# A change to a kernel

A Trainium2 kernel in raw Bass. Each change is traced through the code before it is run; then its result is given, and at the end why.

## The inputs

From the reference program:

~~~python
kernel_name = 'mk_metaformer_d4_conv_nchw96_r4_1760fa'
~~~

The reference program's inputs, by name, type and shape:

~~~text
x: float32 [16, 24, 56, 56]
L0_conv_w_qkv: float32 [24, 288]
L0_conv_pos_emb: float32 [169, 3]
L0_conv_w_out: float32 [96, 24]
L0_conv_b_out: float32 [24]
L0_ffn_W1: float32 [96, 24]
L0_ffn_b1: float32 [96]
L0_ffn_W2: float32 [24, 96]
L0_ffn_b2: float32 [24]
L1_conv_in_proj_w: float32 [96, 24]
L1_conv_conv2d_w: float32 [48, 1, 3, 3]
L1_conv_m_in_proj_w: float32 [96, 48]
L1_conv_m_conv1d_w: float32 [48, 1, 3]
L1_conv_m_conv1d_b: float32 [48]
L1_conv_m_x_proj_w: float32 [35, 48]
L1_conv_m_dt_proj_w: float32 [48, 3]
L1_conv_m_dt_proj_b: float32 [48]
L1_conv_m_A_log: float32 [48, 16]
L1_conv_m_D: float32 [48]
L1_conv_m_out_proj_w: float32 [48, 48]
L1_conv_out_proj_w: float32 [24, 48]
L1_ffn_W1: float32 [96, 24]
L1_ffn_b1: float32 [96]
L1_ffn_W2: float32 [24, 96]
L1_ffn_b2: float32 [24]
L2_conv_xw: float32 [64, 24]
L2_conv_xb: float32 [64]
L2_conv_bcw: float32 [128, 24]
L2_conv_bcb: float32 [128]
L2_conv_dw: float32 [64, 24]
L2_conv_db: float32 [64]
L2_conv_yw: float32 [64, 64]
L2_conv_yb: float32 [64]
L2_conv_mw: float32 [64, 256]
L2_conv_mb: float32 [64]
L2_conv_gw: float32 [64, 256]
L2_conv_gb: float32 [64]
L2_conv_ow: float32 [24, 64]
L2_conv_ob: float32 [24]
L2_ffn_W1: float32 [96, 24]
L2_ffn_b1: float32 [96]
L2_ffn_W2: float32 [24, 96]
L2_ffn_b2: float32 [24]
L3_conv_W_is: float32 [96, 24, 1, 3]
L3_conv_b_is: float32 [96]
L3_conv_W_ss: float32 [96, 24, 3]
L3_conv_b_ss: float32 [96]
L3_ffn_W1: float32 [96, 24]
L3_ffn_b1: float32 [96]
L3_ffn_W2: float32 [24, 96]
L3_ffn_b2: float32 [24]
~~~

## The kernel

This version passes the check below. Parts that the changes do not touch are left out, as marked.

~~~python
from contextlib import ExitStack
import numpy as np
import concourse.bass as bass
from concourse import mybir
F32 = mybir.dt.float32
BF16 = mybir.dt.bfloat16
F16 = mybir.dt.float16
E5M2 = mybir.dt.float8e5
U8 = mybir.dt.uint8
ALU = mybir.AluOpType
ACT = mybir.ActivationFunctionType
AX = mybir.AxisListType
P = 128
# ... lines 14 to 16 left out
PIXELS = SIDE * SIDE
# ... lines 18 to 28 left out
def reached(eng, sem, value):
    if isinstance(value, int) and value <= 0:
        return
    eng.wait_ge(sem, value)
# ... lines 33 to 37 left out
    def sbuf(self, name, shape, dt=F32):
        return self.ctx.enter_context(self.nc.sbuf_tensor(f"{self.tag}_{name}", shape, dt))
    def psum(self, name, shape, dt=F32):
        return self.ctx.enter_context(self.nc.psum_tensor(f"{self.tag}_{name}", shape, dt))
    def sem(self, name):
        handle = self.ctx.enter_context(self.nc.semaphore(f"{self.tag}_{name}"))
        self.numbers.append(handle.num)
        return handle
# ... lines 46 to 70 left out
        self.weights_in = buf.sem("weights_in")
        self.prepared = buf.sem("prepared")
UNROLL = 4
AHEAD = 6
def feed_forward_phase(nc, x, mixed_dram, normed_dram, out_dram, w, st, layer, by_image=False):
    with ExitStack() as ctx:
        buf = Buffers(nc, ctx, f"f{layer + 1}")
# ... lines 78 to 130 left out
        with nc.Block() as block:
# ... lines 132 to 177 left out
            def _(dve):
# ... lines 179 to 213 left out
                def add_mixed(c, turn, u):
                    dve.wait_ge(st.mixed_in[u], (turn + (layer * (CHUNKS // UNROLL) + 1)) * G * 16)
                    dve.tensor_tensor(x[:, bass.ds(c * N, N)], x[:, bass.ds(c * N, N)],
                                      mixed[u][:], ALU.add).then_inc(ff["added"], 1)
                def update(c):
                    dve.wait_ge(ff["biased"], c + 1 + fb)
                    dve.tensor_tensor(x[:, bass.ds(c * N, N)], x[:, bass.ds(c * N, N)],
                                       yb[:], ALU.add).then_inc(ff["updated"], 1)
                def add_bias(c):
                    dve.wait_ge(ff["summed16"], c + 1 + fb)
                    reached(dve, ff["updated"], c + fb)
                    dve.tensor_scalar(yb[:], y16[:], b2[:, 0:1], None,
                                      ALU.add).then_inc(ff["biased"], 1)
                def norm(c, turn, u):
# ... lines 228 to 230 left out
                    dve.tensor_tensor(staged[u % 2][:, :, 1:SIDE + 1],
# ... lines 232 to 234 left out
                                      ALU.mult).then_inc(ln["normed"], 1)
# ... lines 236 to 253 left out
            def _(act):
                load_exp_and_ln(nc)
                act.wait_ge(st.prepared, prep0 + preps)
                def square(s, name, base, c):
                    act.wait_ge(s["centred"], c + 1 + base)
                    act.activation(squares[name][:], xc[name][:, 0:N], ACT.Square
                                   ).then_inc(s["squared"], 1)
                def inverse_deviation(s, name, base, eps, reader, c):
                    act.wait_ge(s["varied"], c + 1 + base)
                    act.activation(logvar[name][:], var[name][:, 0:N], ACT.Ln,
                                   bias=eps[:, 0:1]).then_inc(s["logged"], 1)
# ... lines 265 to 273 left out
                def round_result(c):
                    act.wait_ge(ff["summed"], c + 1 + fb)
# ... lines 276 to 295 left out
            def _(pe):
# ... lines 297 to 304 left out
                def variance(s, name, base, c):
                    reached(pe, s["logged"], c + base)
                    pe.wait_ge(s["squared"], c + 1 + base)
# ... lines 308 to 318 left out
                def second_product(c, p):
# ... lines 320 to 327 left out
                    mm.then_inc(ff["summed"], 1)
                def front(c):
# ... lines 330 to 349 left out
def first_norm_phase(nc, x, normed_dram, w):
    with ExitStack() as ctx:
        buf = Buffers(nc, ctx, "n0")
# ... lines 353 to 361 left out
        weights_in, edges, prepared = (buf.sem(n) for n in ("weights_in", "edges", "prepared"))
# ... lines 363 to 365 left out
        centred, squared, varied, logged, scaled, done = (buf.sem(n) for n in (
# ... lines 367 to 369 left out
        with nc.Block() as block:
# ... lines 371 to 401 left out
            def _(dve):
# ... lines 403 to 409 left out
                for c in range(CHUNKS):
# ... lines 411 to 413 left out
                    dve.tensor_tensor(staged[p][:, :, 1:SIDE + 1],
                                      xc[p][:, 0:N].rearrange("c (r q) -> c r q", q=SIDE),
                                      rstd[p][:].rearrange("c (r q) -> c r q", q=SIDE),
                                      ALU.mult).then_inc(done, 1)
            @block.scalar
            def _(act):
                load_exp_and_ln(nc)
                act.wait_ge(prepared, 2 + RINGS)
                def square(c):
# ... lines 423 to 425 left out
                    act.activation(squares[p][:], xc[p][:, 0:N], ACT.Square).then_inc(squared, 1)
                def logarithm(c):
# ... lines 428 to 430 left out
                    act.activation(rstd[p][:], var[p][:, 0:N], ACT.Ln, bias=eps_c[:, 0:1]
                                   ).then_inc(logged, 1)
                def exponential(c):
                    p = c % RINGS
                    act.wait_ge(logged, c + 1)
                    act.activation(rstd[p][:], rstd[p][:], ACT.Exp, scale=-0.5).then_inc(scaled, 1)
# ... lines 437 to 444 left out
            def _(pe):
# ... lines 446 to 453 left out
                def variance(c):
                    p = c % RINGS
                    pe.wait_ge(squared, c + 1)
# ... lines 457 to 467 left out
        buf = Buffers(nc, ctx, "all")
# ... lines 469 to 484 left out
T = WIN * WIN
# ... lines 486 to 488 left out
HT = HEADS * T
def attention_phase(nc, w, x, normed, mixed):
    with ExitStack() as ctx:
        buf = Buffers(nc, ctx, "att")
# ... lines 493 to 519 left out
        weights_in = buf.sem("weights_in")
        set_up = buf.sem("set_up")
        folded = buf.sem("folded")
# ... lines 523 to 525 left out
        windowed, keyed, keys_sb, valued, vals_sb, scored, topped, shifted, exped, summed, \
            shared, normal, turned, pt_sb, pt2_sb, mixed_up, resulted = (
                buf.sem(n) for n in (
                    "windowed", "keyed", "keys_sb", "valued", "vals_sb", "scored", "topped",
                    "shifted", "exped", "summed", "shared", "normal", "turned", "pt_sb", "pt2_sb",
# ... lines 531 to 539 left out
        with nc.Block() as block:
# ... lines 541 to 561 left out
            def _(pool):
                pool.wait_ge(weights_in, 10 * 16)
                pool.wait_ge(set_up, 9)
                def windows(c, p, turn):
# ... lines 566 to 568 left out
                    pool.tensor_tensor(gate[:, 2:3], gate[:, 0:1], gate[:, 1:2], ALU.add
# ... lines 570 to 576 left out
                def normalize(c, p):
                    pool.wait_ge(shared, c + 1)
                    pool.tensor_tensor(prob[p][:, :, 0:T], prob[p][:, :, 0:T],
                                       share[p][:].unsqueeze(2).to_broadcast(
                                           [P, PAIRS * HEADS, T]), ALU.mult).then_inc(normal, 1)
# ... lines 582 to 591 left out
            def _(pe):
# ... lines 593 to 598 left out
                mm.then_inc(folded, 1)
# ... lines 600 to 613 left out
                def scores(c, p):
                    pe.wait_ge(keys_sb, c + 1)
                    reached(pe, shifted, c)
# ... lines 617 to 657 left out
            def _(act):
# ... lines 659 to 672 left out
                def exponentials(c, p):
                    act.wait_ge(shifted, c + 1)
# ... lines 675 to 696 left out
            def _(dve):
# ... lines 698 to 706 left out
                dve.wait_ge(folded, 1)
                dve.wait_ge(set_up, 8)
                dve.tensor_scalar(
                    mkeys[0:C, 0:96].rearrange("c (h k) -> c h k", h=HEADS)[:, :, 0:C],
                    ps_keys[0:C, 0:96].rearrange("c (h k) -> c h k", h=HEADS)[:, :, 0:C],
                    float(HEAD_DIM) ** -0.5, None, ALU.mult)
# ... lines 713 to 715 left out
                def subtract_maximum(c, p):
# ... lines 717 to 724 left out
                    ).then_inc(shifted, 1)
# ... lines 726 to 729 left out
                def sums(c, p):
                    dve.wait_ge(exped, c + 1)
                    dve.tensor_reduce(total[p][:], prob[p][:, :, 0:T], AX.X, ALU.add
                                      ).then_inc(summed, 1)
                    dve.wait_ge(summed, c + 1)
                    dve.reciprocal(share[p][:], total[p][:]).then_inc(shared, 1)
                def finish(c, p, n_left):
                    dve.wait_ge(mixed_up, c + 1)
                    reached(dve, left[p], n_left * 16)
                    dve.tensor_scalar(
                        result[p][:].rearrange("c r (w s) -> c w r s", w=WINS),
                        ps_out[0:C, 0:N].rearrange("c (w r s) -> c w r s", w=WINS, r=WIN),
                        b_out[:, 0:1], None, ALU.add).then_inc(resulted, 1)
# ... lines 743 to 753 left out
D = 2 * C
STATES = 16
DT_RANK = 3
SMALL = 2.0 ** -6
HALF = 64
MT = 8 * SIDE
STAGES = PIXELS // MT
DUOS = IMAGES // 2
ITEMS = STAGES * DUOS
DB = D // 8
PASSES = STAGES * DB
STEPS = PASSES * 8
TAP_N = 8 * PAD
TAPS_5, TAPS_4 = 5, 4
LEAD = 11
LAG = 10
FIRST, LAST = -LEAD, ITEMS + LAG + 1
def mamba_phase(nc, w, x, normed, mixed):
    with ExitStack() as ctx:
        buf = Buffers(nc, ctx, "mam")
# ... lines 774 to 788 left out
        ident = buf.sbuf("ident", [P, P])
        skips = buf.sbuf("skips", [P, DB, P])
        a_neg = buf.sbuf("a_neg", [P, DB * STATES])
# ... lines 792 to 799 stand in the diff
        zy = [buf.sbuf(f"zy{p}", [P, MT]) for p in range(2)]
        a = [buf.sbuf(f"a{p}", [P, 2, MT]) for p in range(3)]
        h = buf.sbuf("h", [P, 8, MT])
# ... lines 803 to 815 left out
        mag = buf.sbuf("mag", [P, MT])
        rv = buf.sbuf("rv", [P, MT])
        ex = buf.sbuf("ex", [P, MT])
        ln1 = buf.sbuf("ln1", [P, MT])
        es = buf.sbuf("es", [P, MT])
# ... lines 821 to 825 left out
        ps_a = buf.psum("ps_a", [P, BANK])
        ps_b = buf.psum("ps_b", [P, BANK])
        ps_c = buf.psum("ps_c", [P, BANK])
# ... lines 829 to 836 stand in the diff
        bc_in = [buf.sem(f"bc_in{g}") for g in range(4)]
        yg_in = [buf.sem(f"yg_in{p}") for p in range(2)]
        left = [buf.sem(f"left{p}") for p in range(2)]
        y_out = [buf.sem(f"y_out{p}") for p in range(2)]
        xm_out, zs_out, gs_out, bc_out, dt_out = (buf.sem(n) for n in (
            "xm_out", "zs_out", "gs_out", "bc_out", "dt_out"))
        (front_a, front_b, conved, zeed, dted, bced, mixed_out, finished, skipped,
         accumulated) = (buf.sem(n) for n in (
             "front_a", "front_b", "conved", "zeed", "dted", "bced", "mixed_out", "finished",
             "skipped", "accumulated"))
        (silu_a, silu_b, silu_m, silu_z, absed, relued, exped, excess, lned, bc_copied, yi_copied,
         squared, quads, taken, decays) = (buf.sem(n) for n in (
             "silu_a", "silu_b", "silu_m", "silu_z", "absed", "relued", "exped", "excess", "lned",
             "bc_copied", "yi_copied", "squared", "quads", "taken", "decays"))
        driven, scanned, u_made, zed, dts, saved = (buf.sem(n) for n in (
            "driven", "scanned", "u_made", "zed", "dts", "saved"))
        weighed, carried, clipped, sers, summed, gated = (buf.sem(n) for n in (
            "weighed", "carried", "clipped", "sers", "summed", "gated"))
        n_loads = 15
        n_prep = 12 + DB
        def item(i):
            return i if 0 <= i < ITEMS else None
        def done(i):
            return min(max(i, 0), ITEMS)
        def columns(stage):
            return slice(stage * MT, stage * MT + MT)
        with nc.Block() as block:
            @block.sync
            def _(sp):
# ... lines 866 to 875 left out
                def load_taps(m):
                    s, q = divmod(m, DUOS)
                    reached(sp, front_b, m - 1)
                    for i in range(2):
                        for tile, row, dy, dx, n in ((taps_5, 0, 0, 0, 3), (taps_5, 3, 1, 0, 2),
                                                     (taps_4, 0, 1, 2, 1), (taps_4, 1, 2, 0, 3)):
                            shifted = bass.AP(
# ... lines 883 to 885 left out
                            sp.dma_start(tile[m % 2][i][C * row:C * (row + n), :], shifted
# ... lines 887 to 896 left out
                def store_zs(m):
                    sp.wait_ge(silu_z, m + 1)
                    keep_rows(lambda s: zs_d[s], zs, m, zs_out)
                def store_dt(m):
                    sp.wait_ge(dts, m + 1)
                    keep_rows(lambda s: steps_d[s, :, :, 0, :], dt, m, dt_out)
                def store_gs(m):
                    sp.wait_ge(silu_b, m + 1)
                    sp.dma_start(gs_d[m], gs[:]).then_inc(gs_out, 16)
                def store_bc(m):
                    s, q = divmod(m, DUOS)
                    sp.wait_ge(bc_copied, m + 1)
                    sp.dma_start(bc_d[2 * q:2 * q + 2, s], bcs[:]).then_inc(bc_out, 16)
                def load_steps(p):
                    s, b = divmod(p, DB)
                    if b == 0:
                        sp.wait_ge(dt_out, 32 * DUOS * (s + 1))
                        sp.wait_ge(xm_out, 32 * DUOS * (s + 1))
                    reached(sp, decays, 16 * (p - 1))
# ... lines 916 to 950 left out
                def store_result(r):
                    s, q = divmod(r, DUOS)
                    sp.wait_ge(taken, r + 1)
# ... lines 954 to 958 left out
                for j in range(FIRST, LAST):
                    front, inner, r = item(j + LEAD), item(j + LEAD - 1), item(j - LAG)
                    previous, r_done = item(j + LEAD - 2), item(j - LAG - 1)
                    for k in range(6):
                        t = 6 * j + k
                        if t % 8 == 1 and 0 <= t // 8 + 1 < PASSES:
                            load_steps(t // 8 + 1)
                        if t % 8 == 4 and 0 <= t // 8 < PASSES:
# ... lines 967 to 969 left out
                        if t % 8 == 4 and 0 <= t // 8 - 1 < PASSES:
                            store_y(t // 8 - 1)
                        if k == 0 and item(j + LEAD + 1) is not None:
                            load_taps(j + LEAD + 1)
                        if k == 0 and previous is not None:
# ... lines 975 to 981 stand in the diff
                        if k == 5 and inner is not None:
                            store_xm(inner)
                            store_zs(inner)
                        if k == 5 and front is not None:
                            store_gs(front)
# ... lines 987 to 990 left out
            def _(pe):
                pe.wait_ge(weights_in, (n_loads + 2) * 16)
                pe.matmul(ps_u[0:D, 0:D], wx_dt[:], wdt[:], start=True, stop=True)
                pe.matmul(ps_u[HALF:HALF + D, 0:D], wx_dt[:], wdt[:], start=True, stop=True
                          ).then_inc(folded, 1)
                pe.wait_ge(prepared, n_prep)
                def project(m, i):
                    if i == 0:
                        pe.wait_ge(taps_in[m % 2], 128 * (m // 2 + 1))
                    ps = (ps_a, ps_b)[i]
                    for part, (tile, weights) in enumerate(((taps_5, win_5), (taps_4, win_4))):
                        rows = tile[m % 2][i][:].rearrange("c (r q) -> c r q", q=PAD)
                        mm = pe.matmul(ps[:, 0:MT], weights[:, i, :], rows[:, :, 0:SIDE],
                                       start=(part == 0), stop=(part == 1))
                    mm.then_inc((front_a, front_b)[i], 1)
                def convolve(m):
                    pe.wait_ge(silu_b, m + 1)
                    pe.wait_ge(carried, 2 * m + 2)
                    reached(pe, bc_copied, m)
                    for tap in range(3):
                        mm = pe.matmul(ps_c[:, 0:MT], win2[:, tap, :], xg[m % 2][:, tap:tap + MT],
                                       start=(tap == 0), stop=(tap == 2))
                    mm.then_inc(conved, 1)
                def project_z(m):
                    pe.wait_ge(silu_a, min(m + 2, ITEMS))
                    pe.matmul(ps_a[:, 0:MT], win_z[:], xg[m % 2][:, 2:2 + MT], start=True, stop=True
                              ).then_inc(zeed, 1)
                def project_dt(m):
                    pe.wait_ge(silu_m, m + 1)
                    pe.wait_ge(silu_b, min(m + 2, ITEMS))
# ... lines 1021 to 1025 left out
                def out_inner(r, m):
                    pe.wait_ge(yg_in[r % 2], 48 * (r // 2 + 1))
                    pe.wait_ge(silu_z, done(m + 1))
                    reached(pe, yi_copied, r)
                    pe.matmul(ps_a[:, 0:MT], w_mo[:], yt[r % 2][:], start=True, stop=True
                              ).then_inc(mixed_out, 1)
                def out_outer(r, m):
                    pe.wait_ge(gated, r + 1)
                    reached(pe, bc_copied, done(m))
                    reached(pe, taken, r)
# ... lines 1036 to 1046 left out
                        mm = pe.matmul(ps_y[p % 2][:, 0:MT], ident[:], hc[t % 2][:, i, :],
                                       start=False, stop=(t % 8 == 7 and i == 1))
                    mm.then_inc(accumulated, 1)
                for j in range(FIRST, LAST):
# ... lines 1051 to 1075 stand in the diff
                        if k == 4 and r is not None:
                            out_inner(r, j + LEAD - 1)
            @block.scalar
            def _(act):
# ... lines 1080 to 1087 stand in the diff
                    if i == 0:
                        reached(act, zeed, m - 1)
                        reached(act, gs_out, 16 * m)
                    ps = (ps_a, ps_b)[i]
# ... lines 1092 to 1094 left out
                    act.activation(gs[other, :], ps[other, 0:MT], ACT.Silu
                                   ).then_inc((silu_a, silu_b)[i], 1)
                def activate_inner(m):
# ... lines 1098 to 1100 left out
                    act.activation(xm[:], ps_c[:, 0:MT], ACT.Silu, bias=conv_b[:, 0:1]
                                   ).then_inc(silu_m, 1)
                def activate_z(m):
                    act.wait_ge(zeed, m + 1)
                    reached(act, zs_out, 32 * m)
                    act.activation(zs[:], ps_a[:, 0:MT], ACT.Silu).then_inc(silu_z, 1)
                def step_logs(m):
                    act.wait_ge(dted, m + 1)
                    act.activation(mag[:], ps_b[:, 0:MT], ACT.Abs, bias=dt_b[:, 0:1]
                                   ).then_inc(absed, 1)
                    reached(act, summed, m)
                    act.activation(rv[:], ps_b[:, 0:MT], ACT.Relu, bias=dt_b[:, 0:1]
                                   ).then_inc(relued, 1)
                    act.wait_ge(absed, m + 1)
                    reached(act, clipped, m)
                    act.activation(ex[:], mag[:], ACT.Exp, scale=-1.0).then_inc(exped, 1)
                    act.wait_ge(exped, m + 1)
# ... lines 1118 to 1124 stand in the diff
                    act.activation(bcs[:], ps_c[0:HALF, 0:MT], ACT.Copy).then_inc(bc_copied, 1)
                def quadratic(m):
                    act.wait_ge(clipped, m + 1)
                    reached(act, sers, m)
                    act.activation(quad[:], es[:], ACT.Square, bias=quad_b, scale=3.0 ** -0.5
                                   ).then_inc(squared, 1)
                    act.wait_ge(squared, m + 1)
                    act.activation(quad[:], quad[:], ACT.Identity, bias=quad_c).then_inc(quads, 1)
                def copy_inner(r):
                    act.wait_ge(mixed_out, r + 1)
                    reached(act, finished, r)
                    act.activation(yi[:], ps_a[:, 0:MT], ACT.Copy).then_inc(yi_copied, 1)
                def take_result(r):
                    act.wait_ge(finished, r + 1)
                    reached(act, left[r % 2], 32 * (r // 2))
                    act.activation(res[r % 2][:], ps_c[0:HALF, 0:MT], ACT.Copy).then_inc(taken, 1)
                def decay(t):
# ... lines 1142 to 1145 left out
                    for i in range(2):
                        at = p % DB * STATES + 2 * pair + i
                        act.activation(a[t % 3][:, i, :], ft[p % 2][:, 0, :], ACT.Exp,
                                       scale=a_neg[:, at:at + 1]).then_inc(decays, 1)
                def save(t):
                    p, pair = divmod(t, 8)
                    at = p % DB * STATES + 2 * pair - 2
                    row = (2 * t - 2) % 8
                    act.wait_ge(scanned, 2 * t + 2)
                    act.activation(kept[:, at:at + 4], h[:, row:row + 4, MT - 1], ACT.Copy
# ... lines 1156 to 1168 stand in the diff
                            if front is not None:
                                gate_image(front, 0)
                                gate_image(front, 1)
                            if inner is not None:
                                activate_inner(inner)
                                activate_z(inner)
                            load_exp_and_ln(nc)
                        if k == 4 and inner is not None:
                            step_logs(inner)
                        if k == 5 and inner is not None:
# ... lines 1179 to 1186 stand in the diff
                def made(ins):
                    n_made[0] += 1
# ... lines 1189 to 1198 stand in the diff
                dve.wait_ge(weights_in, (n_loads + 2) * 16)
                for weights, tap in ((win_5, bs[0:TAPS_5 * C, 0, 0:2 * P]),
                                     (win_4, bs[0:TAPS_4 * C, 1, 0:2 * P])):
                    flat = weights[:].rearrange("c i m -> c (i m)")
                    made(dve.tensor_tensor(flat, flat, tap, ALU.mult))
                made(dve.tensor_tensor(win2[:].rearrange("c t m -> c (t m)"),
                                       win2[:].rearrange("c t m -> c (t m)"), cs[:, 0, 0:384],
                                       ALU.mult))
                for b in range(DB):
                    made(dve.tensor_scalar(skips[:, b, :], ident[:], skip_col[:, b:b + 1], None,
# ... lines 1209 to 1216 stand in the diff
                made(dve.tensor_copy(w_dt[HALF:HALF + D, HALF:HALF + D],
                                     ps_u[HALF:HALF + D, 0:D]))
                dve.wait_ge(prepared, n_prep)
                def make_u(p):
                    dve.wait_ge(ft_in[p % 2], 16 * (p // 2 + 1))
                    reached(dve, driven, 16 * p)
                    dve.tensor_tensor(ps_u[:, 0:MT], ft[p % 2][:, 0, :], ft[p % 2][:, 1, :],
                                      ALU.mult).then_inc(u_made, 1)
                def drive(t, i):
                    p, pair = divmod(t, 8)
                    n = 2 * t + i
                    if pair == 0 and i == 0:
                        dve.wait_ge(u_made, p + 1)
                    if pair % 2 == 0 and i == 0:
                        dve.wait_ge(bc_in[pair // 2], 32 * (p // DB + 1))
                    reached(dve, scanned, n - 1)
                    dve.tensor_tensor(dbx[:, i, 0:MT], ps_u[:, 0:MT], bs[:, 2 * pair + i, :],
                                      ALU.mult).then_inc(driven, 1)
                def scan(t, i):
                    p, pair = divmod(t, 8)
                    n = 2 * t + i
                    at = p % DB * STATES + 2 * pair + i
                    dve.wait_ge(driven, n + 1)
                    if i == 0:
                        reached(dve, weighed, t - 3)
                        if t % 2 == 0:
                            reached(dve, saved, t // 2 - 1)
                    dve.wait_ge(decays, n + 1)
                    dve.tensor_tensor_scan(h[:, n % 8, :], a[t % 3][:, i, :], dbx[:, i, 0:MT],
                                           kept[:, at:at + 1], ALU.mult, ALU.add
                                           ).then_inc(scanned, 1)
                def times_z(p):
                    dve.wait_ge(accumulated, 8 * (p + 1))
# ... lines 1250 to 1277 stand in the diff
                def weigh(t):
                    p, pair = divmod(t, 8)
                    pool.wait_ge(scanned, 2 * t + 2)
                    reached(pool, accumulated, t - 1)
# ... lines 1282 to 1284 left out
                    pool.tensor_tensor(hc[t % 2][:], h[:, row:row + 2, :],
                                       cs[:, 2 * pair:2 * pair + 2, :], ALU.mult
                                       ).then_inc(weighed, 1)
                def carry(m):
                    q = m % DUOS
                    pool.wait_ge(silu_b, m + 1)
# ... lines 1291 to 1293 left out
                def clip(m):
                    pool.wait_ge(exped, m + 1)
                    reached(pool, dts, m)
                    pool.tensor_scalar(es[:], ex[:], SMALL, None, ALU.min).then_inc(clipped, 1)
# ... lines 1298 to 1323 stand in the diff
BY_ROW, FORWARD = (0, 2), (0, 1)
ORDER = (0, 2, 1, 3)
def four_scan_phase(nc, w, x, normed, mixed):
    with ExitStack() as ctx:
        buf = Buffers(nc, ctx, "scan")
# ... lines 1329 to 1346 left out
        drive = buf.sbuf("drive", [P, 2 * PIXELS])
# ... lines 1348 to 1359 left out
        weights_in, prepared, folded = (buf.sem(n) for n in ("weights_in", "prepared", "folded"))
# ... lines 1361 to 1366 left out
        U, DELTA, B_, C_ = range(4)
        counters = ((projected, 4), (sided, 4), (multiplied, 1), (fronted, 1), (turned, 6),
                    (scanned, DIRS), (weighed, DIRS), (merged, 1), (gated, 1), (outed, 1))
        def done(c, per_chunk=1):
            return (c + 3) * per_chunk
        def stages(eng, slot, tail):
            def stage(f, b, half):
                peeled = b is not None and isinstance(b, int) and b == 0
# ... lines 1375 to 1377 left out
                with eng.Fori(0, K // 2 - int(peeled)) as t:
                    for p in range(2):
                        slot(f, b, half, t + int(peeled), p, b is not None)
# ... lines 1381 to 1396 left out
        with nc.Block() as block:
# ... lines 1398 to 1420 left out
            def _(pe):
# ... lines 1422 to 1430 left out
                mm.then_inc(folded, 1)
# ... lines 1432 to 1437 left out
                def slot(f, b, half, t, p, has_tail):
                    if f is not None:
# ... lines 1440 to 1446 left out
                    if b is None:
# ... lines 1448 to 1460 left out
            def _(act):
                act.wait_ge(weights_in, 9 * 16)
                act.wait_ge(prepared, 2)
                def open_gate(c, p):
                    act.wait_ge(merged, done(c))
                    act.wait_ge(gated, done(c - 2))
                    act.activation(gate[p][:], ps_gate[:, 0:N], ACT.Sigmoid,
                                   bias=merge_b[:, 1:2]).then_inc(sigmoided, 1)
                def store(c, p, earlier):
                    act.wait_ge(outed, done(c))
                    reached(act, left[p], earlier * 32)
                    act.activation(result[p][:], ps_out[0:LAT, 0:N], ACT.Identity,
                                   bias=b_out[:, 0:1]).then_inc(resulted, 1)
# ... lines 1474 to 1480 left out
                def slot(f, b, half, t, p, has_tail):
                    if has_tail:
                        open_gate(b * K + (t * 2 + p) - 1, 1 - p)
                    if b is not None:
# ... lines 1485 to 1487 left out
                        for n in range(1, DIRS):
                            for i, tile in enumerate((decay, drive)):
# ... lines 1490 to 1496 left out
                    if f is not None:
# ... lines 1498 to 1504 left out
                        act.activation(us[p][:], ps_in[U][:, 0:N], ACT.Identity,
                                       bias=biases[:, U:U + 1]).then_inc(sided, 1)
                        act.wait_ge(projected, done(c - 1, 4) + 2)
                        act.activation(ring(decay, half)[:, at], ps_in[DELTA][:, 0:N],
                                       ACT.Sigmoid, bias=minus_db[:, 0:1], scale=-1.0
                                       ).then_inc(sided, 1)
                        act.activation(rest[p][:], ps_in[DELTA][:, 0:N], ACT.Sigmoid,
                                       bias=biases[:, DELTA:DELTA + 1]).then_inc(sided, 1)
                        act.wait_ge(projected, done(c, 4))
                        act.activation(ring(cs, half)[:, at], ps_in[C_][:, 0:N], ACT.Identity,
                                       bias=biases[:, C_:C_ + 1]).then_inc(sided, 1)
                stages(act, slot, tail)
            @block.vector
            def _(dve):
# ... lines 1519 to 1526 left out
                dve.wait_ge(folded, 1)
                dve.wait_ge(prepared, 1)
                dve.tensor_scalar(minus_db[:], biases[:, DELTA:DELTA + 1], -1.0, None, ALU.mult)
# ... lines 1530 to 1534 left out
                dve.tensor_tensor(merge_b[:, 0:1], merge_b[:, 0:1], ps_in[1][:, 0:1], ALU.add)
                dve.tensor_tensor(merge_b[:, 1:2], merge_b[:, 1:2], ps_in[2][:, 0:1], ALU.add
                                  ).then_inc(prepared, 1)
                dve.wait_ge(prepared, 2)
                def tail(c, p):
                    dve.wait_ge(sigmoided, c + 1)
                    dve.wait_ge(outed, done(c - 2))
                    dve.scalar_tensor_tensor(prod[p][:], ps_merged[:, 0:N], merge_b[:, 0:1],
                                             gate[p][:], ALU.add, ALU.mult).then_inc(gated, 1)
                def slot(f, b, half, t, p, has_tail):
                    if b is not None:
# ... lines 1546 to 1548 left out
                        dve.tensor_scalar(start[p][:].rearrange("p (o w) -> p o w", w=2),
                                          h[1 - p][:].rearrange("p (o w) n -> p o (w n)", w=2)
                                          [:, :, N - 1:N + 1],
                                          keep[:, bass.ds(t * 2 + p, 1)], None, ALU.mult
# ... lines 1553 to 1555 left out
                        for n, d in enumerate(ORDER):
                            if n == 0:
                                a = in_order(decay, 1 - half, d, t, p)
                                v = in_order(drive, 1 - half, d, t, p)
# ... lines 1560 to 1565 left out
                            dve.tensor_tensor_scan(out, a, v, start[p][:, n:n + 1],
                                                   ALU.mult, ALU.add).then_inc(scanned, 1)
                            if n == 0 and has_tail:
                                tail(c - 1, 1 - p)
                    if f is not None:
# ... lines 1571 to 1573 left out
                        dve.scalar_tensor_tensor(ub[p][:], ps_in[B_][:, 0:N],
                                                 biases[:, B_:B_ + 1], us[p][:], ALU.add,
                                                 ALU.mult).then_inc(multiplied, 1)
                        dve.wait_ge(multiplied, done(c))
                        dve.tensor_tensor(ring(drive, half)[:, bass.ds((t * 2 + p) * N, N)],
                                          ub[p][:], rest[p][:], ALU.mult).then_inc(fronted, 1)
                stages(dve, slot, tail)
            @block.gpsimd
            def _(pool):
                def slot(f, b, half, t, p, has_tail):
                    if b is None:
# ... lines 1585 to 1587 left out
                    for n, d in enumerate(ORDER):
# ... lines 1589 to 1595 left out
                        pool.tensor_tensor(out, hd, in_order(cs, 1 - half, d, t, p), ALU.mult
# ... lines 1597 to 1600 left out
def row_lstm_phase(nc, w, x, normed, mixed):
    with ExitStack() as ctx:
        buf = Buffers(nc, ctx, "lstm")
# ... lines 1604 to 1614 left out
        weights_in, zeroed, stored = (buf.sem(n) for n in ("weights_in", "zeroed", "stored"))
        summed, tanhed, sigmoided, kepts, addeds, cells, squasheds, hidden = (
            buf.sem(n) for n in ("summed", "tanhed", "sigmoided", "kepts", "addeds", "cells",
# ... lines 1618 to 1625 left out
        with nc.Block() as block:
# ... lines 1627 to 1647 left out
            def _(pe):
# ... lines 1649 to 1660 left out
                def row(y, p, last):
                    pe.wait_ge(hidden, y)
                    for q in range(GATES):
# ... lines 1664 to 1668 left out
                        if q != 1:
                            mm.then_inc(summed, 1)
# ... lines 1671 to 1675 left out
            def _(act):
                def row(y, p, last):
                    act.wait_ge(summed, y * 3 + 1)
# ... lines 1679 to 1681 left out
                    act.wait_ge(summed, y * 3 + 2)
# ... lines 1683 to 1685 left out
                    act.wait_ge(summed, y * 3 + 3)
# ... lines 1687 to 1695 left out
            def _(dve):
# ... lines 1697 to 1701 left out
                def row(y, p, last):
# ... lines 1703 to 1705 left out
                    dve.tensor_tensor(kept[p][:], gates[p][:, 0], cell[:], ALU.mult
                                      ).then_inc(kepts, 1)
                    dve.wait_ge(tanhed, y + 1)
                    dve.tensor_tensor(added[p][:], gates[p][:, 1], new[p][:], ALU.mult
# ... lines 1710 to 1712 left out
                    dve.tensor_tensor(cell[:], kept[p][:], added[p][:], ALU.add
# ... lines 1714 to 1716 left out
                    dve.tensor_tensor(
                        hs[:, :, bass.ds(y + 1, 1), 1:SIDE + 1].rearrange(
                            "c j o q -> c j (o q)"), gates[p][:, 2], squashed[p][:], ALU.mult
                    ).then_inc(hidden, 1)
                each_row(dve, row)
def laid_out(a):
# ... lines 1723 to 1747 left out
    bias = a["L0_conv_pos_emb"][index].transpose(0, 2, 1).reshape(T, 1, HT)
# ... lines 1749 to 1756 left out
def mamba_layout(a, w):
# ... lines 1758 to 1770 left out
    inner, conv1 = a["L1_conv_m_in_proj_w"], a["L1_conv_m_conv1d_w"].reshape(D, 3)
# ... lines 1772 to 1852 left out
~~~

## The check

Each version is built for the chip and then run in the instruction-level simulator with its race detector on. The run must end, and the outputs must be finite and agree with the reference within bounds. A version can fail by a data race, a semaphore race, a deadlock, NaN or inf, wrong values, a read of memory that it has not written, or a refusal by the build. The simulator fills memory that was never written with NaN and refuses most reads of bytes that still belong to an earlier tile. The race detector takes semaphore waits and drains, with what follows from them, as order. Queue order serves between TensorE's matmuls and transposes, except in the row-tile case below; on another engine it does not order a compute instruction's write after an earlier compute instruction's read, whatever the distance. It also counts as data races, when nothing orders them, two engines on one PSUM bank and 32-partition quadrant, reads included; two matmuls from different row tiles of one tiling mode into one bank and quadrant; and two Pool instructions in which different Q7 cores both read or both write the same 16 partitions, the cores being counted from each operand's start partition. A wait on an engine's compute instruction covers its earlier compute instructions. Most reads of SBUF or PSUM bytes last written under another tensor's name are refused, padding included.

## Change 1, to the kernel above

~~~diff
--- before.py
+++ after.py
@@ -792,8 +792,8 @@
         skip_col = buf.sbuf("skip_col", [P, DB])
         conv_b = buf.sbuf("conv_b", [P, 1])
         dt_b = buf.sbuf("dt_b", [P, 1])
-        consts = buf.sbuf("consts", [P, 6])
-        below, above, quad_b, quad_c, log_b, zero = (consts[:, i:i + 1] for i in range(6))
+        consts = buf.sbuf("consts", [P, 4])
+        below, quad_b, quad_c, one = (consts[:, i:i + 1] for i in range(4))
         bs = buf.sbuf("bs", [P, STATES, MT])
         cs = buf.sbuf("cs", [P, STATES, MT])
         ft = [buf.sbuf(f"ft{p}", [P, 2, MT]) for p in range(2)]
@@ -829,8 +829,8 @@
         ps_u = buf.psum("ps_u", [P, BANK])
         ps_y = [buf.psum(f"ps_y{p}", [P, BANK]) for p in range(2)]
         dbx = buf.psum("dbx", [P, 2, BANK])
-        (weights_in, folded, logged0, exp_a, prep, prepared) = (buf.sem(n) for n in (
-            "weights_in", "folded", "logged0", "exp_a", "prep", "prepared"))
+        (weights_in, folded, exp_a, prepared) = (buf.sem(n) for n in (
+            "weights_in", "folded", "exp_a", "prepared"))
         taps_in = [buf.sem(f"taps_in{p}") for p in range(2)]
         ft_in = [buf.sem(f"ft_in{p}") for p in range(2)]
         zy_in = [buf.sem(f"zy_in{p}") for p in range(2)]
@@ -975,7 +975,7 @@
                             store_bc(previous)
                         if k == 1 and item(j - LAG + 1) is not None:
                             load_gated(j - LAG + 1)
-                        if k == 3 and previous is not None:
+                        if k == 4 and previous is not None:
                             store_dt(previous)
                         if k == 3 and r_done is not None:
                             store_result(r_done)
@@ -1051,25 +1051,25 @@
                     front, inner, r = item(j + LEAD), item(j + LEAD - 1), item(j - LAG)
                     for k in range(6):
                         t = 6 * j + k - 1
-                        if k == 0 and front is not None:
-                            reached(pe, silu_a, front)
-                            reached(pe, silu_z, done(front - 1))
-                            reached(pe, yi_copied, done(j - LAG))
-                            project(front, 0)
-                        if k == 1 and front is not None:
-                            reached(pe, silu_b, front)
-                            reached(pe, relued, done(front - 1))
-                            project(front, 1)
+                        if k == 3 and inner is not None:
+                            reached(pe, taken, done(j - LAG))
+                            convolve(inner)
+                            project_z(inner)
                         if 0 <= t < STEPS:
                             if t % 8 == 0:
                                 skip(t // 8)
                             accumulate(t)
                         if k == 1 and item(j - LAG - 1) is not None:
                             out_outer(j - LAG - 1, j + LEAD - 1)
-                        if k == 3 and inner is not None:
-                            reached(pe, taken, done(j - LAG))
-                            convolve(inner)
-                            project_z(inner)
+                        if k == 1 and front is not None:
+                            reached(pe, silu_a, front)
+                            reached(pe, silu_z, done(front - 1))
+                            reached(pe, yi_copied, done(j - LAG))
+                            project(front, 0)
+                        if k == 2 and front is not None:
+                            reached(pe, silu_b, front)
+                            reached(pe, relued, done(front - 1))
+                            project(front, 1)
                         if k == 4 and inner is not None:
                             project_dt(inner)
                             project_bc(inner)
@@ -1080,8 +1080,6 @@
                 load_exp_and_ln(nc)
                 act.wait_ge(weights_in, (n_loads + 2) * 16)
                 act.activation(a_neg[:], a_neg[:], ACT.Exp).then_inc(exp_a, 1)
-                act.wait_ge(prep, 1)
-                act.activation(log_b, zero, ACT.Ln, bias=above).then_inc(logged0, 1)
                 act.wait_ge(prepared, n_prep)
                 def gate_image(m, i):
                     act.wait_ge((front_a, front_b)[i], m + 1)
@@ -1118,7 +1116,8 @@
                     act.activation(mag[:], ex[:], ACT.Relu, bias=below).then_inc(excess, 1)
                     act.wait_ge(excess, m + 1)
                     reached(act, dts, m)
-                    act.activation(ln1[:], mag[:], ACT.Ln, bias=above).then_inc(lned, 1)
+                    act.activation(ln1[:], mag[:], ACT.Ln, bias=one, scale=1.0 / (1.0 + SMALL)
+                                   ).then_inc(lned, 1)
                 def copy_bc(m):
                     act.wait_ge(bced, m + 1)
                     reached(act, bc_out, 16 * m)
@@ -1156,13 +1155,16 @@
                                    ).then_inc(saved, 1)
                 for j in range(FIRST, LAST):
                     front, inner, r = item(j + LEAD), item(j + LEAD - 1), item(j - LAG)
+                    previous = item(j + LEAD - 2)
                     for k in range(6):
                         t = 6 * j + k + 2
                         if 0 <= t < STEPS:
                             decay(t)
                         if t % 2 == 0 and 0 <= t - 3 < STEPS:
                             save(t - 3)
-                        if k == 2 and item(j - LAG - 1) is not None:
+                        if k == 1 and previous is not None:
+                            quadratic(previous)
+                        if k == 3 and item(j - LAG - 1) is not None:
                             take_result(j - LAG - 1)
                         if k == 3 and (front is not None or inner is not None):
                             load_silu(nc)
@@ -1179,8 +1181,6 @@
                             copy_bc(inner)
                         if k == 5 and r is not None:
                             copy_inner(r)
-                        if k == 5 and inner is not None:
-                            quadratic(inner)
             @block.vector
             def _(dve):
                 n_made = [0]
@@ -1189,10 +1189,9 @@
                     ins.then_inc(prepared, 1)
                     return n_made[0]
                 dve.memset(below, -SMALL)
-                dve.memset(above, 1.0 + SMALL)
+                dve.memset(one, 1.0)
                 dve.memset(quad_b, -(3.0 ** 0.5) / 4)
                 dve.memset(quad_c, 13.0 / 16)
-                dve.memset(zero, 0.0).then_inc(prep, 1)
                 made(dve.memset(w_dt[:], 0.0))
                 for tile in (tails, kept, yt[0], yt[1]):
                     made(dve.memset(tile[:], 0.0))
@@ -1209,8 +1208,6 @@
                                            ALU.mult))
                 dve.wait_ge(exp_a, 1)
                 made(dve.tensor_scalar(a_neg[:], a_neg[:], -1.0, None, ALU.mult))
-                dve.wait_ge(logged0, 1)
-                made(dve.tensor_scalar(log_b, log_b, -1.0, None, ALU.mult))
                 dve.wait_ge(folded, 1)
                 dve.wait_ge(prepared, 1)
                 made(dve.tensor_copy(w_dt[0:D, 0:D], ps_u[0:D, 0:D]))
@@ -1250,28 +1247,19 @@
                     dve.wait_ge(zy_in[p % 2], 16 * (p // 2 + 1))
                     dve.tensor_tensor(zy[p % 2][:], ps_y[p % 2][:, 0:MT], zy[p % 2][:], ALU.mult
                                       ).then_inc(zed, 1)
-                def step_size(m):
-                    dve.wait_ge(lned, m + 1)
-                    dve.wait_ge(summed, m + 1)
-                    reached(dve, dt_out, 32 * m)
-                    dve.scalar_tensor_tensor(dt[:], ln1[:], log_b, es[:], ALU.add, ALU.add
-                                             ).then_inc(dts, 1)
-                for j in range(FIRST, LAST):
-                    previous = item(j + LEAD - 2)
-                    for k in range(6):
-                        t = 6 * j + k
-                        if 0 <= t < STEPS:
-                            if t % 8 == 0:
-                                make_u(t // 8)
-                            drive(t, 0)
-                            drive(t, 1)
-                        if t % 8 == 3 and 0 <= t // 8 - 1 < PASSES:
-                            times_z(t // 8 - 1)
-                        if k == 2 and previous is not None:
-                            step_size(previous)
-                        if 0 <= t < STEPS:
-                            scan(t, 0)
-                            scan(t, 1)
+                make_u(0)
+                for t in range(STEPS + 4):
+                    p = t // 8
+                    if t < STEPS:
+                        drive(t, 0)
+                        drive(t, 1)
+                        scan(t, 0)
+                    if t % 8 == 7 and p + 1 < PASSES:
+                        make_u(p + 1)
+                    if t % 8 == 3 and p > 0:
+                        times_z(p - 1)
+                    if t < STEPS:
+                        scan(t, 1)
             @block.gpsimd
             def _(pool):
                 pool.wait_ge(prepared, n_prep)
@@ -1298,26 +1286,36 @@
                 def series(m):
                     pool.wait_ge(quads, m + 1)
                     pool.tensor_tensor(es[:], quad[:], es[:], ALU.mult).then_inc(sers, 1)
+                def add_positive(m):
                     pool.wait_ge(sers, m + 1)
                     pool.tensor_tensor(es[:], es[:], rv[:], ALU.add).then_inc(summed, 1)
+                def step_size(m):
+                    pool.wait_ge(lned, m + 1)
+                    pool.wait_ge(summed, m + 1)
+                    reached(pool, dt_out, 32 * m)
+                    pool.tensor_tensor(dt[:], ln1[:], es[:], ALU.add).then_inc(dts, 1)
                 def times_gate(r):
                     pool.wait_ge(yi_copied, r + 1)
                     pool.wait_ge(yg_in[r % 2], 48 * (r // 2 + 1))
                     pool.tensor_tensor(yi[:], yi[:], gt[r % 2][:], ALU.mult).then_inc(gated, 1)
                 for j in range(FIRST, LAST):
                     front, inner = item(j + LEAD), item(j + LEAD - 1)
-                    previous = item(j + LEAD - 2)
+                    previous, r = item(j + LEAD - 2), item(j - LAG)
                     for k in range(6):
                         t = 6 * j + k
                         if 0 <= t < STEPS:
                             weigh(t)
-                        if k == 0 and previous is not None:
+                        if k == 1 and previous is not None:
                             series(previous)
-                        if k == 0 and item(j - LAG - 1) is not None:
-                            times_gate(j - LAG - 1)
+                        if k == 2 and previous is not None:
+                            add_positive(previous)
+                        if k == 3 and previous is not None:
+                            step_size(previous)
                         if k == 4 and front is not None:
                             carry(front)
-                        if k == 4 and inner is not None:
+                        if k == 5 and r is not None:
+                            times_gate(r)
+                        if k == 5 and inner is not None:
                             clip(inner)
 LAT = 64
 DIRS = 4
~~~

### Trace

1. The diff in order.
 - consts shrinks from [P, 6] to [P, 4]. The names above, log_b and zero go, and one arrives.
 - Semaphores logged0 and prep are dropped.
 - SP: store_dt moves from k == 3 to k == 4.
 - PE: convolve and project_z move ahead of accumulate at k == 3. project(front, 0) moves from k == 0 to k == 1, and project(front, 1) from k == 1 to k == 2.
 - ACT: the prologue Ln that made log_b is removed. ln1 becomes Ln with bias=one and scale=1/(1+SMALL). quadratic moves from k == 5 to k == 1 as quadratic(previous), and take_result moves from k == 2 to k == 3.
 - DVE prologue: memset(above) becomes memset(one), memset(zero) with its prep increment goes, and the wait on logged0 and the made(...) on log_b go.
 - DVE main loop: rewritten flat over t, with step_size gone.
 - Pool: series is split, step_size arrives, and times_gate and clip are rescheduled.

2. consts: do all readers of the old names go? The printed uses of above are its memset, the log_b Ln and the ln1 Ln; of zero, its memset and the same log_b Ln; of log_b, that Ln, its negation and step_size. All are removed or rewritten. `below, quad_b, quad_c, one` are four columns, each filled by a memset on DVE before first use. No name is left dangling in printed lines.

3. Algebra of ln1. Before: ln(mag + 1 + SMALL) plus log_b, where log_b = -ln(1 + SMALL). After: ln(mag/(1 + SMALL) + 1), which equals ln((mag + 1 + SMALL)/(1 + SMALL)). The two agree, so dropping log_b from the sum is consistent: dt = ln1 + es.

4. Who orders the const memsets for ACT now that `act.wait_ge(prep, 1)` is gone? ACT reads below, one, quad_b and quad_c only after `act.wait_ge(prepared, n_prep)`. The memsets precede the first made(...) on DVE, and a wait on an engine's compute instruction covers its earlier compute instructions. The ordering therefore rests wholly on prepared, which makes its count the next thing to check.

5. Count of prepared. The semaphore is incremented through made in the DVE prologue, and the whole prologue is printed from `def made(ins)` to `dve.wait_ge(prepared, n_prep)`. The target is `n_prep = 12 + DB`, in printed lines that no hunk touches: the hunk at 829 ends at zy_in, and the next begins at 975 with an unchanged offset.

 Before the change:
 - made(memset(w_dt)): 1.
 - tails, kept, yt[0], yt[1]: 4 more, 5.
 - win_5 and win_4: 2 more, 7.
 - win2: 8.
 - skips over range(DB): 8 + DB.
 - a_neg negated: 9 + DB.
 - log_b negated: 10 + DB.
 - the two copies into w_dt: 12 + DB.

 This meets the constant exactly, so the passing code has no other increment on this semaphore.

6. The same count after the change. `made(dve.tensor_scalar(log_b, log_b, -1.0, None, ALU.mult))` is deleted. The replacement `dve.memset(one, 1.0)` is bare, with neither made nor then_inc; the memsets of below, quad_b and quad_c are bare too. The sum is 1 + 4 + 2 + 1 + DB + 1 + 2 = 11 + DB. Can anything else supply the missing one? made is local to the DVE block, and no changed line on SP, ACT, PE or Pool increments prepared. Since the old total was exact, no hidden line does so either. The semaphore stops at 11 + DB.

7. Consequence, engine by engine. DVE reaches `dve.wait_ge(prepared, n_prep)` with every made instruction already issued. When all complete, the value is 11 + DB, and DVE waits for 12 + DB. PE has issued its two folding matmuls and then stands at `pe.wait_ge(prepared, n_prep)`. ACT has issued the Exp on a_neg and stands at `act.wait_ge(prepared, n_prep)`. Pool's first line is the same wait. None of the four can add an increment, because nothing they issue later touches prepared, and SP's work depends on signals such as silu_b and decays from engines that never start. The prologue has no way forward, on any schedule.

8. Does the prologue stop earlier, or race before that point? DVE waits on weights_in, which SP's loads raise; on exp_a, which ACT raises after weights_in; on folded, which PE raises before its own prepared wait; and on prepared at 1. All four are met. The removed log_b pair took its logged0 wait with it, and neither remaining neighbour used that wait for data: a_neg is ordered by exp_a, and the w_dt copies by folded and by prepared >= 1. No new unordered access shows in the prologue.

9. Remaining places, briefly. In the flat DVE loop, before which make_u(0) stands, t = 0 runs drive(0, 0), drive(0, 1), scan(0, 0), scan(0, 1). At t = 7, make_u(1) comes after drive(7, 1), so its wait driven >= 16 is met by that drive. The last times_z runs at t = STEPS + 3 for p - 1 = PASSES - 1, inside range(STEPS + 4). Pool's step_size reads ln1, es and dt, which are SBUF tiles; as the Trainium skill's PSUM page states, GpSimd cannot reach PSUM, and these operands do not ask it to. yi's reuse in times_gate is ordered by yi_copied. None of these lines is reached.

10. Weighing. The arithmetic and the new operands hold. The fault is the removed made(...) against an unchanged n_prep = 12 + DB: one increment short, certain, and met in the mamba prologue before any of the reordered loop work. The forecast is that DVE, PE, ACT and Pool all wait on prepared for ever and the run does not end.

Verdict before the run: it deadlocks (chance of passing: 2 in 100).

### Result

The version deadlocked.

~~~text
DeadlockException: Deadlock detected!
simulate(): machine quiescent with 12 timeline(s) still parked — deadlock:
  The program has branches, so an instruction said to be still to come may never run.
  Core 0: DVE is stuck at I-11583 (EventSemaphore, just before kernel.py:1220): mam_prepared (Sem178) is 17 and must be >= 18. Everything found on this core that adds to it has run; DVE I-11581 (TensorCopy, kernel.py:1214) is the last in program order.
  Core 0: PL is stuck at I-15903 (EventSemaphore, just before kernel.py:1279): mam_prepared (Sem178) is 17 and must be >= 18. Everything found on this core that adds to it has run; DVE I-11581 (TensorCopy, kernel.py:1214) is the last in program order.
  Core 0: ACT is stuck at I-7776 (LoadActFuncSet, kernel.py:58): mam_prepared (Sem178) is 17 and must be >= 18. Everyth
~~~

## Trying a fix

Steps 5 to 7 found this fault. The message gives `mam_prepared` as 17 against 18 for DVE, PL and ACT; that is 11 + DB against `n_prep = 12 + DB`, with DB at 6. The ACT line is cut short, and the other parked timelines are not shown.

~~~diff
--- before.py
+++ after.py
@@ -854,5 +854,5 @@
             "weighed", "carried", "clipped", "sers", "summed", "gated"))
         n_loads = 15
-        n_prep = 12 + DB
+        n_prep = 11 + DB
         def item(i):
             return i if 0 <= i < ITEMS else None
~~~

The eleven fixed increments plus DB now meet every wait that uses `n_prep`, and the bare const memsets still precede the first counted instruction. The risk lies in the reordered loops, which run for the first time. There `store_dt` at k == 4 still precedes the `load_steps` at k == 5 that needs it, and Pool's `step_size` precedes ACT's `step_logs` of the next item. Left-out waits remain a moderate risk. Chance of passing: 85 in 100.

The patched version gave wrong values.

~~~text
output 0 (16, 24, 56, 56): relative error 1.835e-01 (under 2e-2 is asked for); farthest at (13, 6, 24, 46): 14.940351486206055 for 143.9760284423828
~~~

### A second try, on top of the first

The first try cured the deadlock; the run now ends, and a second fault that it hid shows as output 0 at relative error 1.835e-01. The message names no instruction. Recounting the reordered loops finds each printed read on its own item, so the arithmetic of `ln1` is left, likely here. Where `ex` is at most SMALL, `mag` is 0, and `dt` must be `es` alone. The old sum added `log_b`, the negated ACT result for the same argument `above`, which cancels any table error exactly. The change takes `ACT.Ln` of 1.0 and cancels nothing, so a small table error would swamp a tiny `dt`. Step 3 compared only real-number algebra. The repair restores the measured `log_b`, adds it on ACT, leaves `step_size` on Pool and the new schedule, and counts the extra preparation.

~~~diff
--- before.py
+++ after.py
@@ -793,6 +793,6 @@
         conv_b = buf.sbuf("conv_b", [P, 1])
         dt_b = buf.sbuf("dt_b", [P, 1])
-        consts = buf.sbuf("consts", [P, 4])
-        below, quad_b, quad_c, one = (consts[:, i:i + 1] for i in range(4))
+        consts = buf.sbuf("consts", [P, 6])
+        below, above, quad_b, quad_c, log_b, zero = (consts[:, i:i + 1] for i in range(6))
         bs = buf.sbuf("bs", [P, STATES, MT])
         cs = buf.sbuf("cs", [P, STATES, MT])
@@ -830,6 +830,6 @@
         ps_y = [buf.psum(f"ps_y{p}", [P, BANK]) for p in range(2)]
         dbx = buf.psum("dbx", [P, 2, BANK])
-        (weights_in, folded, exp_a, prepared) = (buf.sem(n) for n in (
-            "weights_in", "folded", "exp_a", "prepared"))
+        (weights_in, folded, logged0, exp_a, prep, prepared) = (buf.sem(n) for n in (
+            "weights_in", "folded", "logged0", "exp_a", "prep", "prepared"))
         taps_in = [buf.sem(f"taps_in{p}") for p in range(2)]
         ft_in = [buf.sem(f"ft_in{p}") for p in range(2)]
@@ -854,5 +854,5 @@
             "weighed", "carried", "clipped", "sers", "summed", "gated"))
         n_loads = 15
-        n_prep = 11 + DB
+        n_prep = 12 + DB
         def item(i):
             return i if 0 <= i < ITEMS else None
@@ -1081,4 +1081,6 @@
                 act.wait_ge(weights_in, (n_loads + 2) * 16)
                 act.activation(a_neg[:], a_neg[:], ACT.Exp).then_inc(exp_a, 1)
+                act.wait_ge(prep, 1)
+                act.activation(log_b, zero, ACT.Ln, bias=above).then_inc(logged0, 1)
                 act.wait_ge(prepared, n_prep)
                 def gate_image(m, i):
@@ -1117,6 +1119,7 @@
                     act.wait_ge(excess, m + 1)
                     reached(act, dts, m)
-                    act.activation(ln1[:], mag[:], ACT.Ln, bias=one, scale=1.0 / (1.0 + SMALL)
-                                   ).then_inc(lned, 1)
+                    act.activation(ln1[:], mag[:], ACT.Ln, bias=above).then_inc(lned, 1)
+                    act.wait_ge(lned, 2 * m + 1)
+                    act.activation(ln1[:], ln1[:], ACT.Identity, bias=log_b).then_inc(lned, 1)
                 def copy_bc(m):
                     act.wait_ge(bced, m + 1)
@@ -1190,7 +1193,8 @@
                     return n_made[0]
                 dve.memset(below, -SMALL)
-                dve.memset(one, 1.0)
+                dve.memset(above, 1.0 + SMALL)
                 dve.memset(quad_b, -(3.0 ** 0.5) / 4)
                 dve.memset(quad_c, 13.0 / 16)
+                dve.memset(zero, 0.0).then_inc(prep, 1)
                 made(dve.memset(w_dt[:], 0.0))
                 for tile in (tails, kept, yt[0], yt[1]):
@@ -1209,4 +1213,6 @@
                 dve.wait_ge(exp_a, 1)
                 made(dve.tensor_scalar(a_neg[:], a_neg[:], -1.0, None, ALU.mult))
+                dve.wait_ge(logged0, 1)
+                made(dve.tensor_scalar(log_b, log_b, -1.0, None, ALU.mult))
                 dve.wait_ge(folded, 1)
                 dve.wait_ge(prepared, 1)
@@ -1291,5 +1297,5 @@
                     pool.tensor_tensor(es[:], es[:], rv[:], ALU.add).then_inc(summed, 1)
                 def step_size(m):
-                    pool.wait_ge(lned, m + 1)
+                    pool.wait_ge(lned, 2 * m + 2)
                     pool.wait_ge(summed, m + 1)
                     reached(pool, dt_out, 32 * m)
~~~

The sum is again ln1, then `log_b`, then `es`, so an element whose `mag` is 0 gives exactly `es`. `lned` now rises twice per item, and both waits count that; the next item's increments follow `dts`. The preparation count returns to 12 + DB with one more `made`. The two semaphores and two columns fitted before. The main risk is that the wrong values come from a left-out line and not from the logarithm. Chance of passing: 77 in 100.

The patched version passed the check.

The first patched run ended, so the count cured the deadlock. The second patch takes that count back to `12 + DB` and restores the `made` call on `log_b` in its place. The last run confirms the logarithm repair, not on a chip; bias, scale and `log_b` were not tested apart, so a table error at 1.0 is unproven. The pair does not cancel "any table error exactly", only the one at `mag` 0. It gives up the folded Ln, the smaller `consts` and the two dropped semaphores, and adds an ACT instruction with a wait.

## Why change 1 failed

Two faults stood in the change. The first: a wait above the sum of all increments never ends. The rule comes from the code and the message. The `made` call on `log_b` kept that sum level with the target before the change. A chip would hang too (not run): the Trainium skill's page on hangs lists unsatisfiable semaphore waits as a cause.

The second showed once the run ended: two formulas that are equal in real numbers need not be equal on an engine that approximates the function. The Trainium skill's page on ScalarE says that it evaluates a piecewise cubic. The passing kernel measured its offset with the same function at the same argument, so at `mag` equal to 0 the difference was exactly 0 and `dt` was `es`. `ACT.Ln` with `bias=one` has no such partner. Between the two patched runs the schedule stayed and the logarithm's form changed back, with one more ordered ACT step. The values then agreed, which bears out the formula as the fault, though not its size at any one input.

The trace in hindsight. The forecast of a deadlock was right, and steps 5 to 7 decided it. Their inference that an exact old total rules out a hidden increment does not follow, since `wait_ge` also passes on a surplus; the printed value settles it.

The trace missed the second fault. Step 3 compared the logarithms in real numbers only, and step 10 concluded that the arithmetic holds; the first patched run gave wrong values, and restoring the old form cured them. A check at `mag` equal to 0 would have raised the question, because there the old sum is exact whatever the engine returns.

Step 9 says that `step_size` reads `dt`; in `pool.tensor_tensor(dt[:], ln1[:], es[:], ALU.add)` it writes `dt` and reads `ln1` and `es`. The failing version never reached those loops. The second patched version keeps the flat DVE loop, `step_size` on Pool and the moved slots, and passes with them.

To carry over. When a change removes a setup instruction that increments a counted semaphore, recount all increments against the literal target of its waits, here `n_prep`, and check whether each replacement instruction increments too. Then ask what the removed instruction computed: a constant measured on the engine may cancel that engine's own error, which a formula equal only in real numbers does not.
